# A change to a kernel

A Trainium2 kernel in raw Bass. Each change is traced through the code before it is run; then its result is given, and at the end why.

## The inputs

From the reference program:

~~~python
kernel_name = 'mk_early_fusion_d2_tok_img512_r4_1bf166'
~~~

The reference program's inputs, by name, type and shape:

~~~text
x: float32 [32, 3, 96, 96]
txt: float32 [32, 77, 128]
L0_tok_W_main: float32 [64, 768]
L0_tok_b_main: float32 [64]
L0_tok_W_sx: float32 [16, 768]
L0_tok_b_sx: float32 [16]
L0_tok_W_sy: float32 [16, 768]
L0_tok_b_sy: float32 [16]
L0_tok_ln_g: float32 [128]
L0_tok_ln_b: float32 [128]
L0_attn_qkv1_w: float32 [128, 384]
L0_attn_qkv2_w: float32 [128, 384]
L0_attn_proj_w: float32 [128, 128]
L0_attn_conv1_w: float32 [16, 6]
L0_attn_conv1_b: float32 [16]
L0_attn_conv2_w: float32 [4, 16]
L0_attn_conv2_b: float32 [4]
L0_attn_chain_logit: float32 []
L0_ffn_Wg: float32 [128, 8]
L0_ffn_W1: float32 [8, 128, 256]
L0_ffn_b1: float32 [8, 256]
L0_ffn_W2: float32 [8, 256, 128]
L0_ffn_b2: float32 [8, 128]
L1_attn_Wq: float32 [128, 128]
L1_attn_bq: float32 [128]
L1_attn_Wk: float32 [128, 128]
L1_attn_bk: float32 [128]
L1_attn_Wv: float32 [128, 128]
L1_attn_bv: float32 [128]
L1_attn_Wo: float32 [128, 128]
L1_attn_bo: float32 [128]
L1_attn_rel_k: float32 [137, 16]
L1_attn_rel_v: float32 [137, 16]
L1_ffn_router_w: float32 [128, 8]
L1_ffn_router_b: float32 [8]
L1_ffn_Wi: float32 [8, 128, 512]
L1_ffn_Wh: float32 [8, 128, 512]
L1_ffn_b: float32 [8, 512]
L1_ffn_Wo: float32 [8, 128, 128]
L1_ffn_bo: float32 [8, 128]
~~~

## The kernel

This version passes the check below. Parts that the changes do not touch are left out, as marked.

~~~python
from contextlib import ExitStack, contextmanager
import numpy as np
import concourse.bass as bass
from concourse import mybir
F32 = mybir.dt.float32
F16 = mybir.dt.float16
ALU = mybir.AluOpType
ACT = mybir.ActivationFunctionType
AX_X = mybir.AxisListType.X
B = 32
NT = 36
TX = 77
N = NT + TX
D = 128
# ... lines 15 to 19 left out
class Steps:
    def __init__(self, engine, sem, loop=0, per=0):
        self.engine, self.sem, self.base, self.per, self.n = engine, sem, loop * per, per, 0
    def done(self, instruction):
        instruction.then_inc(self.sem, 1)
        self.n += 1
        self.engine.wait_ge(self.sem, self.base + self.n)
    def close(self):
        assert self.n == self.per, (self.n, self.per)
class Phase:
# ... lines 30 to 37 left out
    def sb(self, name, shape, dtype=F32):
        return self.ctx.enter_context(self.nc.sbuf_tensor(f"{self.name}_{name}", shape, dtype))
    def sem(self, name):
        self.sems.append(self.nc.alloc_semaphore(f"{self.name}_{name}"))
        return self.sems[-1]
# ... lines 43 to 46 left out
def signal(engine, instruction, sem, count):
    instruction.then_inc(sem, 1)
    engine.wait_ge(sem, count)
def after(engine, sem, count):
    if count > 0:
        engine.wait_ge(sem, count)
def ln_tiles(ph, tag, parts):
    return {n: ph.sb(f"{tag}_{n}", [parts, B, 6] if n == "stats" else [parts, B])
            for n in ("stats", "sum", "diff", "var", "std", "rstd", "offset")}
def ln_variance(dve, steps, t, images, var_ready):
    st = t["stats"][:, images]
    dve.tensor_tensor(t["sum"][:, images], st[:, :, 1], st[:, :, 4], ALU.add).then_inc(steps.sem, 1)
    dve.tensor_tensor(t["diff"][:, images], st[:, :, 1], st[:, :, 4], ALU.subtract).then_inc(steps.sem, 1)
    steps.n += 2
    steps.done(dve.tensor_tensor(t["var"][:, images], st[:, :, 2], st[:, :, 5], ALU.add))
    steps.done(dve.scalar_tensor_tensor(t["diff"][:, images], t["diff"][:, images], D / 4.0, t["diff"][:, images], ALU.mult, ALU.mult))
    dve.tensor_tensor(t["var"][:, images], t["diff"][:, images], t["var"][:, images], ALU.add).then_inc(var_ready, 1)
def ln_scale(dve, steps, t, images, scale_ready):
# ... lines 65 to 78 stand in the diff
        with ph.block() as block:
            @block.vector
            def _(dve):
                steps = Steps(dve, s["dve_step"])
                def statistics(g, which):
                    for i in which:
                        dve.bn_stats(t["stats"][:, M * g + i, :], h[:, M * g + i, :]).then_inc(s["stats_done"], 1)
                def scale(g):
                    dve.wait_ge(s["std_ready"], g + 1)
                    ln_scale(dve, steps, t, images(g), s["scale_ready"])
                    dve.wait_ge(s["scale_ready"], g + 1)
                    for b in range(M * g + BY_ACT, M * g + M):
                        dve.tensor_scalar(hn[:, b, :], h[:, b, :], t["rstd"][:, b:b + 1], t["offset"][:, b:b + 1],
                                          ALU.mult, ALU.add).then_inc(s["by_dve"], 1)
                for g in range(G):
                    statistics(g, range(0, 3))
                    if g:
                        scale(g - 1)
                    statistics(g, range(3, M))
                    dve.wait_ge(s["stats_done"], M * (g + 1))
                    ln_variance(dve, steps, t, images(g), s["var_ready"])
# ... lines 100 to 105 stand in the diff
                        if i < BY_ACT:
                            pe.wait_ge(s["by_act"], BY_ACT * g + i + 1)
                        else:
                            pe.wait_ge(s["by_dve"], BY_DVE * g + i - BY_ACT + 1)
# ... lines 110 to 115 stand in the diff
                    act.wait_ge(s["var_ready"], g + 1)
                    act.activation(t["std"][:, images(g)], t["var"][:, images(g)], ACT.Sqrt, bias=eps[0:N], scale=1.0 / D)\
                       .then_inc(s["std_ready"], 1)
                root(0)
                for g in range(G):
                    act.wait_ge(s["scale_ready"], g + 1)
                    for b in range(M * g, M * g + BY_ACT):
                        act.activation(hn[:, b, :], h[:, b, :], ACT.Identity, bias=t["offset"][:, b:b + 1],
                                       scale=t["rstd"][:, b:b + 1]).then_inc(s["by_act"], 1)
                    if g + 1 < G:
                        root(g + 1)
                    for k in range(2 * g, 2 * g + 2):
                        act.wait_ge(s["turned"], k + 1)
                        act.activation(hT[:, 4 * k:4 * k + 4, :], ps[:, k, 0:4 * N].rearrange("p (b n) -> p b n", n=N),
                                       ACT.Copy).then_inc(s["moved"], 1)
                act.wait_ge(s["moved"], B // 4)
def front(nc, h, hT, ps, ident, eps, dram, next_loads, w_chain, next_in):
    CW, M, G, PARTS = 14, 8, B // 8, 4
    COLS = M * NT
    with Phase(nc, "front") as ph:
        sb = ph.sb
        xv, xh = sb("xv", [128, 3, B * 6, CW]), sb("xh", [128, 3, B, CW, 6])
        w_main, w_x, w_y = sb("w_main", [128, 2, 3, 64]), sb("w_x", [128, PARTS, 3, 32]), sb("w_y", [128, PARTS, 3, 32])
        bias, gain, shift = sb("bias", [D, 1]), sb("gain", [NT, D]), sb("shift", [NT, D])
# ... lines 140 to 146 stand in the diff
        txt_in = [ph.sem(f"txt_in{g}") for g in range(G)]
        def images(g):
            return slice(M * g, M * g + M)
        with ph.block() as block:
            @block.sync
            def _(sp):
                sp.dma_start(w_x[:], dram["tok_w_x"]).then_inc(s["weights_in"], 16)
                for g in range(G):
                    rows = slice(6 * M * g, 6 * M * (g + 1))
                    sp.dma_start(xv[:, :, rows, :], dram["x_v"][:, :, rows, :]).then_inc(x_in[g], 16)
                    if g == 0:
                        sp.dma_start(w_y[:], dram["tok_w_y"]).then_inc(s["weights_in"], 16)
# ... lines 159 to 167 stand in the diff
                sp.dma_start(w_chain[:], dram["la_chain"].partition_broadcast(N)).then_inc(next_in, 16)
            @block.tensor
            def _(pe):
                def embed(g, steps):
                    for i in steps:
# ... lines 173 to 183 left out
                    if last:
                        mm.then_inc(s["tokens_made"], 1)
                def turn_tokens(g):
                    pe.wait_ge(s["tokT_ready"], g + 1)
                    after(pe, s["tok_normed"], M * (g - 1))
                    for i in range(M):
                        tr = pe.transpose(ps[0:NT, 2 + 2 * (g % 2) + i // 4, i % 4 * D:(i % 4 + 1) * D],
                                          tokT[:, g % 2, i * NT:(i + 1) * NT], ident[:])
                    tr.then_inc(s["tok_turned"], 1)
                def turn_rows(g):
                    for half in range(2):
                        after(pe, s["hT_ready"], 2 * (g - 1) + half + 1)
                        for i in range(4 * half, 4 * half + 4):
# ... lines 197 to 203 stand in the diff
                    embed(g, range(0, 3))
# ... lines 205 to 215 stand in the diff
                    act.wait_ge(s["tokens_made"], g + 1)
                    after(act, s["tok_turned"], g - 1)
                    act.activation(tokT[:, g % 2], ps[:, g % 2, 0:COLS], ACT.Identity, bias=bias[:]).then_inc(s["tokT_ready"], 1)
                def root(g, t, parts, var, std):
                    act.wait_ge(s[var], g + 1)
                    act.activation(t["std"][:, images(g)], t["var"][:, images(g)], ACT.Sqrt, bias=eps[0:parts], scale=1.0 / D)\
                       .then_inc(s[std], 1)
                def norm_tokens(g):
                    act.wait_ge(s["tok_scale"], g + 1)
                    after(act, s["h_ready"], g - 1)
                    for i in range(M):
                        b = M * g + i
                        act.activation(tok[:, g % 2, i, :], ps[0:NT, 2 + 2 * (g % 2) + i // 4, i % 4 * D:(i % 4 + 1) * D], ACT.Identity,
                                       bias=tok_ln["offset"][:, b:b + 1], scale=tok_ln["rstd"][:, b:b + 1]).then_inc(s["tok_normed"], 1)
                def norm_rows(g):
                    act.wait_ge(s["row_scale"], g + 1)
                    after(act, s["row_turned"], 2 * (g - 1))
                    for i in range(M):
                        b = M * g + i
                        act.activation(hn[:, g % 2, i, :], h[:, b, :], ACT.Identity, bias=row_ln["offset"][:, b:b + 1],
                                       scale=row_ln["rstd"][:, b:b + 1]).then_inc(s["row_normed"], 1)
                def move_rows(g):
                    for half in range(2):
                        act.wait_ge(s["row_turned"], 2 * g + half + 1)
# ... lines 240 to 246 stand in the diff
                    norm_tokens(g)
                    if g + 1 < G:
                        move_tokens(g + 1)
# ... lines 250 to 257 stand in the diff
            @block.vector
            def _(dve):
                tok_steps, row_steps = Steps(dve, s["tok_step"]), Steps(dve, s["row_step"])
                def tok_stats(g):
                    dve.wait_ge(s["tok_turned"], g + 1)
                    for i in range(M):
                        dve.bn_stats(tok_ln["stats"][:, M * g + i, :],
                                     ps[0:NT, 2 + 2 * (g % 2) + i // 4, i % 4 * D:(i % 4 + 1) * D]).then_inc(s["tok_stats"], 1)
                    dve.wait_ge(s["tok_stats"], M * (g + 1))
# ... lines 267 to 269 left out
                def gains(g):
                    dve.wait_ge(s["tok_normed"], M * (g + 1))
                    x = tok[:, g % 2]
                    dve.tensor_tensor(x, x, gain[:].unsqueeze(1).broadcast_to([NT, M, D]), ALU.mult).then_inc(s["gained"], 1)
                def shifts(g):
# ... lines 275 to 281 stand in the diff
                        ln_variance(dve, tok_steps, tok_ln, images(g), s["tok_var"])
                    if g:
                        dve.wait_ge(s["h_ready"], g)
                        dve.wait_ge(txt_in[g - 1], 16)
                        row_stats(g - 1, range(0, 3))
                    if g < G:
                        dve.wait_ge(s["tok_std"], g + 1)
                        ln_scale(dve, tok_steps, tok_ln, images(g), s["tok_scale"])
# ... lines 290 to 300 left out
def logic_attention(nc, h, hT, ps, ident, eps, dram):
    W = H * N
    R, G, C = 16, 7, 6
# ... lines 304 to 306 left out
    CA, CB, GA, X, Y = 0, 2, 4, 6, 7
    SCORED = (1, 3, 4, 6)
    maps = nc.dram_tensor("la_maps", (SAVED, N, C, W), F32, kind="Internal").ap()
    with Phase(nc, "la") as ph:
        sb = ph.sb
# ... lines 312 to 323 left out
        consts_in = ph.sem("consts_in")
# ... lines 325 to 332 left out
        gate = sb("gate", [N, 4, W])
        diff, soft = sb("diff", [N, W]), sb("soft", [N, W])
        mix, ET = sb("mix", [N, 2, W]), sb("ET", [N, W])
        T, ych, yT = sb("T", [N, D]), sb("ych", [128, 4, N]), sb("yT", [128, N])
# ... lines 337 to 343 left out
        s = {n: ph.sem(n) for n in names}
        ring = [ph.sem(f"ring{i}") for i in range(RING)]
        left_in = [ph.sem(f"left_in{i}") for i in range(2)]
        S_saved, ln_saved = ([ph.sem(f"{n}{i}") for i in range(2)] for n in ("S_saved", "ln_saved"))
        gates_in = [ph.sem(f"gates_in{i}") for i in range(2)]
# ... lines 349 to 367 left out
        with ph.block() as block:
# ... lines 369 to 431 left out
            def _(pool):
                pool.memset(left[:], 0.0).then_inc(s["zeroed"], 1)
                for p in PERIODS:
# ... lines 435 to 440 left out
                    if ok(c):
                        after(pool, s["soft_ready"], c)
                        pool.tensor_tensor(diff[:], S[:, c % 4, 1], S[:, c % 4, 0], ALU.subtract).then_inc(s["diff_ready"], 1)
# ... lines 444 to 446 left out
                    if ok(z):
                        for i in range(2):
# ... lines 449 to 451 left out
                            pool.tensor_tensor(by_head(P[:, z % 2, i]), by_head(S[:, z % 4, i]), per_head(top[:, i]),
                                               ALU.subtract).then_inc(s["shifted"], 1)
# ... lines 454 to 458 left out
            def _(pe):
# ... lines 460 to 516 left out
                def values(f):
                    pe.wait_ge(s["S_out"], 2 * min(f + 2, B))
                    pe.matmul(ps[0:N, X, 0:2 * D], hT[:, f, :], w_v[:], start=True, stop=True).then_inc(s["V_made"], 1)
# ... lines 520 to 545 left out
                def chain(b):
                    pe.wait_ge(s["T_ready"], b + 1)
                    attend(X, T[:], PT[:, 0]).then_inc(s["chain_made"], 1)
# ... lines 549 to 563 left out
                pe.wait_ge(consts_in, ALL_IN)
# ... lines 565 to 597 left out
            def _(act):
# ... lines 599 to 624 left out
                def raise_scores(z):
                    act.wait_ge(s["shifted"], 2 * z + 2)
# ... lines 627 to 631 left out
                def softplus(c):
                    act.wait_ge(s["abs_raised"], c + 1)
                    act.activation(soft[:], soft[:], ACT.Ln, bias=one[0:N]).then_inc(s["soft_logged"], 1)
                def log_product(f, i):
# ... lines 636 to 639 left out
                    act.activation(two(to), banks((CB, CA)[i]), ACT.Ln, bias=tiny[0:N]).then_inc(s["ln_ready"], 1)
                act.wait_ge(consts_in, ALL_IN)
# ... lines 642 to 671 left out
            def _(dve):
# ... lines 673 to 687 left out
                def straight_scores(z, i):
# ... lines 689 to 695 left out
                    dve.tensor_reduce(top[:, i], by_head(x), AX_X, ALU.max).then_inc(s["top_ready"], 1)
                def mixing(m, i):
                    A = mix[:, m % 2]
                    S1, S2, chain = S[:, m % 4, 0], S[:, m % 4, 1], Cr[:, m % 3]
                    if i == 1:
# ... lines 701 to 703 left out
                        done = dve.scalar_tensor_tensor(A, gate[:, 2], -0.5, gate[:, 0], ALU.mult, ALU.add)
                    elif i == 2:
                        dve.wait_ge(s["soft_ready"], m + 1)
                        done = dve.scalar_tensor_tensor(soft[:], gate[:, 1], 1.0, soft[:], ALU.add, ALU.mult)
                    elif i == 3:
                        done = dve.scalar_tensor_tensor(chain, gate[:, 3], 1.0, chain, ALU.add, ALU.mult)
                    elif i == 4:
                        dve.wait_ge(s["mix_step"], 5 * m + 3)
                        done = dve.scalar_tensor_tensor(A, A, 0.5, S2, ALU.add, ALU.mult)
                    elif i == 5:
                        dve.wait_ge(s["mix_step"], 5 * m + 4)
                        done = dve.scalar_tensor_tensor(A, S1, 2.0, A, ALU.mult, ALU.add)
                    done.then_inc(s["mix_step"], 1)
# ... lines 717 to 719 left out
                def mix_sum(m):
                    A = mix[:, m % 2]
# ... lines 722 to 724 left out
                    dve.tensor_reduce(mix_top[:], by_head(A), AX_X, ALU.max).then_inc(s["mix_top_step"], 1)
                def mix_shift(m):
                    A = by_head(mix[:, m % 2])
                    dve.wait_ge(s["mix_top_step"], 2 * m + 2)
                    dve.tensor_tensor(A, A, per_head(mix_top[:]), ALU.subtract).then_inc(s["mixed"], 1)
# ... lines 730 to 750 left out
                def transported(f):
                    dve.wait_ge(s["T_made"], f + 1)
                    after(dve, s["chain_made"], f)
                    dve.tensor_scalar(T[:], ps[0:N, X, 0:D], w_chain[:], None, ALU.mult).then_inc(s["T_ready"], 1)
# ... lines 755 to 774 left out
                dve.wait_ge(consts_in, ALL_IN)
# ... lines 776 to 816 left out
def expert_choice(nc, h, hT, ps, ident, eps, dram):
    E, F, TOP, PLACES = 8, 256, 2 * N // 8, 32
    HALF, Q = B // 2, 4
    GROUPS = HALF // Q
    with Phase(nc, "ec") as ph:
        sb = ph.sb
        hn = sb("hn", [N, B, D])
        w_gate = sb("w_gate", [D, E])
# ... lines 825 to 841 stand in the diff
        left, best = sb("left", [128, 2, N]), sb("best", [128, 2, 4, 8])
        above, equal, rank = sb("above", [128, 2, N]), sb("equal", [128, 2, N]), sb("rank", [128, 2, N])
        room, ones = sb("room", [128, 2]), sb("ones", [128, N])
        hot, weighted = sb("hot", [N, 2, E, Q, PLACES]), sb("weighted", [N, 2, E, Q, PLACES])
        chosen_x = sb("chosen_x", [D, 2, E, HALF, PLACES])
# ... lines 847 to 853 stand in the diff
        def images(q):
            return slice(Q * q, Q * q + Q)
        with ph.block() as block:
            @block.tensor
            def _(pe):
                def gather(q):
                    pe.wait_ge(s["hot_ready"], q + 1)
                    after(pe, s["chosen_x_ready"], q)
                    for i in range(Q):
                        mm = pe.matmul(ps[:, i // 2, i % 2 * 256:(i % 2 + 1) * 256], hn[:, Q * q + i, :], hot[:, q % 2, :, i, :],
                                       start=True, stop=True)
                    mm.then_inc(s["gathered"], 1)
                def turn(q):
                    pe.wait_ge(s["weighted_ready"], q + 1)
                    after(pe, s["back_ready"], q)
                    for e in range(E):
                        tr = pe.transpose(ps[:, 2 + e // HB, e % HB * N:(e % HB + 1) * N],
                                          weighted[:, q % 2, e].rearrange("p i s -> p (i s)"), ident[0:N, 0:N])
                    tr.then_inc(s["turned"], 1)
# ... lines 873 to 888 left out
                def put_back(q):
# ... lines 890 to 894 left out
                    after(pe, s["added"], q if q < 5 else q - 1)
                    for e in range(E):
                        for i in range(Q):
                            rows_of = slice(32 * i, 32 * i + 32)
# ... lines 899 to 908 stand in the diff
                                      ident[0:N, 0:N])
                tr.then_inc(s["rows_made"], 1)
                for k in range(2):
                    pe.wait_ge(s["chosen"], k + 1)
                    pe.transpose(ps[0:N, 6 + k, 0:128], rank[:, k, :], ident[:]).then_inc(s["turned_back"], 1)
                pe.wait_ge(s["place_ready"], 2)
# ... lines 915 to 930 left out
            def _(act):
# ... lines 932 to 936 left out
                def raise_hidden(n):
                    for c in range(2):
                        act.wait_ge(s["hid_made"], 2 * n + c + 1)
                        after(act, s["out_made"], n - 1)
                        act.activation(hid[:, n % 2, c, :, 0:TOP], ps[:, 4 + c, 0:HALF * TOP].rearrange("p (i s) -> p i s", s=TOP),
                                       ACT.Gelu, bias=b1[:, n % E, c:c + 1]).then_inc(s["hid_ready"], 1)
                act.wait_ge(s["shifted"], 1)
                act.activation(gate[:], gate[:], ACT.Exp).then_inc(s["raised"], 1)
# ... lines 945 to 952 left out
            def _(dve):
                steps = Steps(dve, s["dve_step"])
                def one_hot(q):
# ... lines 956 to 959 left out
                    signal(dve, dve.tensor_tensor(x, place[:, images(q), :].rearrange("p i e -> p e i").unsqueeze(3).broadcast_to(shape),
                                                  place_no[:].unsqueeze(1).unsqueeze(1).broadcast_to(shape), ALU.is_equal),
                           s["hot_ready"], q + 1)
                    after(dve, s["turned"], q - 1)
                    dve.tensor_tensor(weighted[:, q % 2], x, gate[:, images(q), :].rearrange("p i e -> p e i").unsqueeze(3).broadcast_to(shape),
                                      ALU.mult).then_inc(s["weighted_ready"], 1)
                def take_back(q):
                    dve.wait_ge(s["turned"], q + 1)
                    dve.tensor_copy(back[:, q].rearrange("p (k e) n -> p k (e n)", k=2), ps[:, 2:4, 0:HB * N]).then_inc(s["back_ready"], 1)
                def take_result(n):
                    k, e = n // E, n % E
                    dve.wait_ge(s["out_made"], n + 1)
                    dve.tensor_tensor(result[:, GROUPS * k:GROUPS * (k + 1), e, :], ps[:, 6 + n % 2, :].rearrange("p (g d) -> p g d", d=D),
                                      b2[:, e, :].unsqueeze(1).broadcast_to([128, GROUPS, D]), ALU.add).then_inc(s["out_ready"], 1)
                def add(q):
                    bank = 4 if q in (5, 7) else 0
                    dve.wait_ge(s["put_back"], q + 1)
                    part = h[:, images(q), :]
# ... lines 978 to 987 stand in the diff
                signal(dve, dve.tensor_tensor(gate[:], gate[:], inv[:].unsqueeze(2).broadcast_to(wide), ALU.mult), s["gate_ready"], 1)
                dve.wait_ge(s["rows_made"], 1)
                steps.done(dve.tensor_copy(rows[:], ps[:, 1, 0:2 * N].rearrange("p (k n) -> p k n", k=2)))
                steps.done(dve.tensor_copy(left[:], rows[:]))
                for k in range(2):
                    for r in range(TOP // 8):
                        steps.done(dve.max(best[:, k, r, :], left[:, k, :]))
                        steps.done(dve.match_replace(left[:, k, :], best[:, k, r, :], left[:, k, :], -1.0))
                    steps.done(dve.max(best[:, k, TOP // 8, :], left[:, k, :]))
                    last = best[:, k, TOP // 8, TOP % 8 - 1:TOP % 8]
                    steps.done(dve.tensor_scalar(above[:, k, :], rows[:, k, :], last, None, ALU.is_gt))
                    steps.done(dve.tensor_scalar(equal[:, k, :], rows[:, k, :], last, None, ALU.is_equal))
                    steps.done(dve.tensor_reduce(room[:, k:k + 1], above[:, k, :], AX_X, ALU.add))
                    steps.done(dve.tensor_scalar(room[:, k:k + 1], room[:, k:k + 1], -1.0, float(TOP), ALU.mult, ALU.add))
                    steps.done(dve.tensor_tensor_scan(rank[:, k, :], ones[:], equal[:, k, :], 0.0, ALU.mult, ALU.add))
                    steps.done(dve.scalar_tensor_tensor(equal[:, k, :], rank[:, k, :], room[:, k:k + 1], equal[:, k, :],
                                                        ALU.is_le, ALU.mult))
                    steps.done(dve.tensor_tensor(above[:, k, :], above[:, k, :], equal[:, k, :], ALU.add))
                    steps.done(dve.tensor_tensor_scan(rank[:, k, :], ones[:], above[:, k, :], 0.0, ALU.mult, ALU.add))
                    dve.tensor_tensor(rank[:, k, :], rank[:, k, :], above[:, k, :], ALU.mult).then_inc(s["chosen"], 1)
                for k in range(2):
                    dve.wait_ge(s["turned_back"], k + 1)
# ... lines 1010 to 1027 left out
def relative_attention(nc, h, hT, ps, ident, dram):
    J = 2 * N - 1
    W = H * N
# ... lines 1031 to 1036 left out
    with Phase(nc, "ra") as ph:
        sb = ph.sb
# ... lines 1039 to 1059 left out
        s = {n: ph.sem(n) for n in names}
# ... lines 1061 to 1066 left out
        def by_bank(x):
# ... lines 1068 to 1070 left out
        with ph.block() as block:
            @block.sync
            def _(sp):
                for tile, name in loads:
                    sp.dma_start(tile[:], dram[name]).then_inc(s["consts_in"], 16)
                for tile, name in rows:
                    sp.dma_start(tile[:], dram[name].partition_broadcast(N)).then_inc(s["consts_in"], 16)
                sp.wait_ge(s["scores_made"], B)
# ... lines 1079 to 1082 left out
            def _(pool):
                pool.wait_ge(s["consts_in"], ALL_IN)
                pool.tensor_tensor(h[:], h[:], b_out[:].unsqueeze(1).broadcast_to([N, B, D]), ALU.add).then_inc(s["bias_added"], 1)
                for b in range(B):
                    pool.wait_ge(s["inv_ready"], b + 1)
                    zb = by_head(z[:, b % 4])
                    pool.tensor_tensor(zb, zb, inv[:, b % 2].unsqueeze(2).broadcast_to([N, H, N]), ALU.mult).then_inc(s["normed"], 1)
            @block.tensor
            def _(pe):
# ... lines 1092 to 1111 left out
                def scores(b):
                    if b >= 1:
                        pe.wait_ge(s["shifted"], b)
# ... lines 1115 to 1123 left out
                    mm.then_inc(s["scores_made"], 1)
                def turn(b):
# ... lines 1126 to 1131 left out
                    tr.then_inc(s["turned"], 1)
# ... lines 1133 to 1174 left out
                pe.wait_ge(s["consts_in"], ALL_IN)
# ... lines 1176 to 1217 left out
            def _(act):
                act.wait_ge(s["consts_in"], ALL_IN)
# ... lines 1220 to 1229 left out
                for b in range(B + 2):
                    if b < B:
                        act.wait_ge(s["shifted"], b + 1)
                        act.activation(z[:, b % 4], z[:, b % 4], ACT.Exp).then_inc(s["raised"], 1)
                    if b >= 2:
                        act.wait_ge(s["turned"], b - 1)
# ... lines 1236 to 1252 left out
            def _(dve):
                def largest(b):
                    dve.wait_ge(s["scores_made"], b + 1)
                    x = ps[0:N, 0:4, 0:2 * N].rearrange("p j (t n) -> p j t n", t=2)
                    signal(dve, dve.tensor_reduce(top[:, b % 2].rearrange("p (j t) -> p j t", t=2), x, AX_X, ALU.max), s["top_step"], b + 1)
                    if b >= 4:
                        dve.wait_ge(s["turned"], b - 3)
                    for j in (0,):
                        dve.tensor_tensor(z[:, b % 4].rearrange("p (j t n) -> p j t n", j=4, t=2), x,
                                          top[:, b % 2].rearrange("p (j t) -> p j t", t=2).unsqueeze(3).broadcast_to([N, 4, 2, N]),
                                          ALU.subtract).then_inc(s["shifted"], 1)
                def sums(b):
                    dve.wait_ge(s["raised"], b + 1)
# ... lines 1266 to 1284 left out
                dve.wait_ge(s["consts_in"], ALL_IN)
                dve.tensor_scalar(q_bias[:], q_scale[:], b_q[:], None, ALU.mult).then_inc(s["bias_set"], 1)
                for c in range(B // Q4):
# ... lines 1288 to 1290 left out
                    dve.tensor_tensor(V[:, Q4 * c:Q4 * c + Q4, :], ps[0:N, bank + 2, :].rearrange("p (b d) -> p b d", d=D),
                                      b_v[:].unsqueeze(1).broadcast_to([N, Q4, D]), ALU.add).then_inc(s["kv_ready"], 1)
# ... lines 1293 to 1318 left out
def lstm_experts(nc, h, hT, ps, ident, eps, dram, out):
    E, K, T = 8, 2, B
# ... lines 1321 to 1323 left out
    PASSES = ((0, 0), (0, 1), (1, 0))
    m_dram = nc.dram_tensor("ls_masks", (T * E * K, NP), F16, kind="Internal").ap()
    w_dram = nc.dram_tensor("ls_weights", (T * E * K, N), F32, kind="Internal").ap()
    halves = (slice(0, N - 1), slice(N - 1, N))
# ... lines 1328 to 1341 stand in the diff
        mask, wmask = sb("mask", [N, T, E, K]), sb("wmask", [N, T, E, K])
        turned_m, turned_w = sb("turned_m", [128, 4, NP], F16), sb("turned_w", [128, 4, N])
        bias = sb("bias", [D, E, 4])
        w_out, b_out = sb("w_out", [D, E, D]), sb("b_out", [E * K, D])
# ... lines 1346 to 1348 left out
        hT_parts = sb("hT_parts", [D, T, 2, NP], F16)
        xm = sb("xm", [D, 2, E, K, 2, NP], F16)
        gates = sb("gates", [D, 2, 3, 2 * C])
        cells = sb("cells", [D, P, 2, 2 * C])
        prod = sb("prod", [D, 2, 2 * C])
# ... lines 1354 to 1360 stand in the diff
        s = {n: ph.sem(n) for n in names}
        choices_in, weights_in = ([s[f"{n}_in{k}"] for k in range(2)] for n in ("choices", "weights"))
        wide = [N, T, E]
# ... lines 1364 to 1372 stand in the diff
                    sp.wait_ge(s["turned_ready"], i + 1)
                    sp.dma_start(rows.rearrange("(k p) n -> p k n", p=128), turned[:]).then_inc(s["turned_stored"], 16)
                def masks(t):
                    k = t % 2
                    if t >= 2:
                        sp.wait_ge(s["xm_ready"], P * (t - 1))
                    sp.dma_start(m_all[:, k].rearrange("p e k n -> p (e k n)"),
                                 m_dram[t * E * K:(t + 1) * E * K, :].rearrange("r n -> (r n)").partition_broadcast(D)
                                 ).then_inc(choices_in[k], 16)
                def weights(t):
# ... lines 1383 to 1387 left out
                    sp.dma_start(w_all[:, k].rearrange("p e c -> p (e c)"),
                                 w_dram[rows, :].rearrange("r n -> (r n)").partition_broadcast(D)).then_inc(weights_in[k], 16)
                    sp.dma_start(w_row[:, k], w_dram[rows, :]).then_inc(weights_in[k], 16)
# ... lines 1391 to 1394 left out
                sp.wait_ge(s["turned_stored"], 32)
# ... lines 1396 to 1400 left out
                for t in range(2, T):
                    if t + 1 < T:
# ... lines 1403 to 1405 left out
                result(T - 2)
                result(T - 1)
                sp.wait_ge(s["rows_out"], 32 * T)
            @block.tensor
            def _(pe):
                def outputs(t):
                    pe.wait_ge(s["hc_ready"], P * (t + 1))
                    if t:
                        pe.wait_ge(s["y_added"], t)
# ... lines 1415 to 1424 stand in the diff
                        tr = pe.transpose(ps[:, i, k * N:(k + 1) * N], m[:, 8 * k:8 * k + 8].rearrange("p t e k -> p (t e k)"),
                                          ident[0:N, 0:N])
                    tr.then_inc(s["turned_made"], 1)
                pe.wait_ge(s["turned_ready"], 2)
                pe.wait_ge(s["w_in_low"], 1)
                for t in range(T):
                    for e in range(E):
# ... lines 1432 to 1450 left out
                        if e == 3 and t:
                            if t == 1:
                                pe.wait_ge(s["consts_in"], 48)
                                pe.wait_ge(weights_in[0], 32)
# ... lines 1455 to 1457 left out
            def _(act):
                def turn(i, dst):
                    act.wait_ge(s["turned_made"], i + 1)
                    act.activation(dst, ps[:, i, 0:4 * N].rearrange("p (k n) -> p k n", k=4), ACT.Copy).then_inc(s["turned_ready"], 1)
                def gate(n, j):
# ... lines 1463 to 1476 left out
                act.activation(by_part[:, 0, :, 0:N], hT[:], ACT.Copy).then_inc(s["hT_high"], 1)
                act.wait_ge(w_in_loaded, 16)
                act.activation(w_in_parts[:, 0], w_in[:], ACT.Copy).then_inc(s["w_in_high"], 1)
                act.wait_ge(w_rec_loaded, 16)
                act.activation(w_rec_parts[:, 0], w_rec[:], ACT.Copy).then_inc(s["w_rec_high"], 1)
                act.wait_ge(s["gap_ready"], 1)
                act.activation(ratio[:], ratio[:], ACT.Exp).then_inc(s["ratio_ready"], 1)
# ... lines 1484 to 1486 left out
                act.wait_ge(s["consts_in"], 48)
# ... lines 1488 to 1505 left out
            def _(dve):
                steps = Steps(dve, s["dve_step"])
# ... lines 1508 to 1524 left out
                def weigh(q):
                    t, p = q // P, q % P
                    dve.wait_ge(weights_in[t % 2], 32 * (t // 2 + 1))
# ... lines 1528 to 1532 left out
                def low_part(q):
# ... lines 1534 to 1536 left out
                    dve.tensor_tensor(pair[1], state[:], pair[0], ALU.subtract).then_inc(s["low_ready"], 1)
# ... lines 1538 to 1551 left out
                    dve.tensor_tensor(cells[:, p, 1], prod[:, 0], prod[:, 1], ALU.add).then_inc(s["cell_ready"], 1)
                def add_outputs(t):
                    dve.wait_ge(s["y_made"], t + 1)
                    dve.tensor_tensor(h[:, t, :], ps[0:N, 7, 0:D], h[:, t, :], ALU.add).then_inc(s["y_added"], 1)
                signal(dve, dve.memset(turned_m[:, :, N:NP], 0.0), s["zero_set"], 1)
# ... lines 1557 to 1566 stand in the diff
                    steps.done(dve.tensor_tensor(pick[:], logit[:], best[:, k, :].unsqueeze(2).broadcast_to(wide), ALU.is_equal))
                    steps.done(dve.tensor_tensor(pick[:], pick[:], order[:].unsqueeze(1).broadcast_to(wide), ALU.mult))
                    steps.done(dve.tensor_reduce(late[:], pick[:], AX_X, ALU.max))
                    picked = dve.tensor_tensor(chosen, pick[:], late[:].unsqueeze(2).broadcast_to(wide), ALU.is_equal)
                    if k == 1:
                        signal(dve, picked, s["masks_ready"], 1)
                    else:
                        steps.done(picked)
                        steps.done(dve.tensor_scalar(pick[:], chosen, -1e38, None, ALU.mult))
                        steps.done(dve.tensor_tensor(logit[:], logit[:], pick[:], ALU.add))
                signal(dve, dve.tensor_tensor(ratio[:], best[:, 1, :], best[:, 0, :], ALU.subtract), s["gap_ready"], 1)
                dve.wait_ge(s["hT_high"], 1)
                signal(dve, dve.tensor_tensor(by_part[:, 1, :, 0:N], hT[:], by_part[:, 0, :, 0:N], ALU.subtract), s["hT_low"], 1)
                dve.wait_ge(s["ratio_ready"], 1)
                steps.done(dve.tensor_scalar(late[:], ratio[:], 1.0, None, ALU.add))
                steps.done(dve.reciprocal(weight[:, 0, :], late[:]))
                steps.done(dve.tensor_tensor(weight[:, 1, :], ratio[:], weight[:, 0, :], ALU.mult))
                for k in range(K):
                    w = dve.tensor_tensor(wmask[:, :, :, k], mask[:, :, :, k], weight[:, k, :].unsqueeze(2).broadcast_to(wide), ALU.mult)
                    if k == 1:
                        w.then_inc(s["masks_ready"], 1)
                dve.wait_ge(s["w_in_high"], 1)
                dve.tensor_tensor(w_in_parts[:, 1], w_in[:], w_in_parts[:, 0], ALU.subtract).then_inc(s["w_in_low"], 1)
# ... lines 1590 to 1592 left out
                dve.tensor_tensor(w_rec_parts[:, 1], w_rec[:], w_rec_parts[:, 0], ALU.subtract).then_inc(s["w_rec_low"], 1)
# ... lines 1594 to 1611 left out
def build(nc, dram, out):
    with ExitStack() as ctx:
        def sb(name, shape):
            return ctx.enter_context(nc.sbuf_tensor(name, shape, F32))
        h = sb("h", [N, B, D])
        hT = sb("hT", [D, B, N])
        ident = sb("ident", [128, 128])
        eps = sb("eps", [128, 1])
        ps = ctx.enter_context(nc.psum_tensor("ps", [128, 8, BANK], F32))
        const_in = ctx.enter_context(nc.semaphore("const_in"))
        eps_set = ctx.enter_context(nc.semaphore("eps_set"))
        with nc.Block() as block:
            @block.sync
            def _(sp):
                sp.dma_start(ident[:], dram["ident"]).then_inc(const_in, 16)
                sp.wait_ge(const_in, 16)
            @block.vector
            def _(dve):
                dve.memset(eps[:], LN_EPS).then_inc(eps_set, 1)
# ... lines 1631 to 1636 left out
def host_layout(a):
# ... lines 1638 to 1707 left out
    gate = [0, 1, 3, 2]
# ... lines 1709 to 1719 left out
    dram = {k: nc.dram_tensor("in_" + k, v.shape, F32, kind="ExternalInput").ap() for k, v in arrays.items()}
# ... lines 1721 to 1724 left out
~~~

## The check

Each version is built for the chip and then run in the instruction-level simulator with its race detector on. The run must end, and the outputs must be finite and agree with the reference within bounds. A version can fail by a data race, a semaphore race, a deadlock, NaN or inf, wrong values, a read of memory that it has not written, or a refusal by the build. The simulator fills memory that was never written with NaN and refuses most reads of bytes that still belong to an earlier tile. The race detector takes semaphore waits and drains, with what follows from them, as order. Queue order serves between TensorE's matmuls and transposes, except in the row-tile case below; on another engine it does not order a compute instruction's write after an earlier compute instruction's read, whatever the distance. It also counts as data races, when nothing orders them, two engines on one PSUM bank and 32-partition quadrant, reads included; two matmuls from different row tiles of one tiling mode into one bank and quadrant; and two Pool instructions in which different Q7 cores both read or both write the same 16 partitions, the cores being counted from each operand's start partition. A wait on an engine's compute instruction covers its earlier compute instructions. Most reads of SBUF or PSUM bytes last written under another tensor's name are refused, padding included.

## Change 1, to the kernel above

~~~diff
--- before.py
+++ after.py
@@ -65,14 +65,16 @@
     steps.done(dve.reciprocal(t["rstd"][:, images], t["std"][:, images]))
     dve.scalar_tensor_tensor(t["offset"][:, images], t["sum"][:, images], -0.5, t["rstd"][:, images], ALU.mult, ALU.mult)\
        .then_inc(scale_ready, 1)
-def norm_and_turn(nc, name, h, hT, ps, ident, eps, hn=None):
+def scores_of(ps):
+    return ps[0:N, :, 4 * N:4 * N + 32].rearrange("p k (i e) -> p k i e", e=8)
+def norm_and_turn(nc, name, h, hT, ps, ident, eps, hn=None, gate=None, gate_in=None, gate_count=0):
     M, G, BY_ACT = 8, B // 8, 6
     BY_DVE = M - BY_ACT
     with Phase(nc, name) as ph:
         if hn is None:
             hn = ph.sb("hn", [N, B, D])
         t = ln_tiles(ph, "ln", N)
-        names = "stats_done var_ready std_ready scale_ready dve_step by_act by_dve turned moved".split()
+        names = "stats_done var_ready std_ready scale_ready dve_step by_act by_dve turned moved gated".split()
         s = {n: ph.sem(n) for n in names}
         def images(g):
             return slice(M * g, M * g + M)
@@ -100,6 +102,17 @@
                 scale(G - 1)
             @block.tensor
             def _(pe):
+                def gate_products(g):
+                    if g == 0:
+                        pe.wait_ge(gate_in, gate_count)
+                    for k in range(2 * g, 2 * g + 2):
+                        pe.wait_ge(s["moved"], k + 1)
+                        for i in range(4):
+                            mm = pe.matmul(ps[0:N, k, 4 * N + 8 * i:4 * N + 8 * i + 8], hT[:, 4 * k + i, :], gate[:],
+                                           start=True, stop=True)
+                    mm.then_inc(s["gated"], 1)
+                    if g == G - 1:
+                        pe.wait_ge(s["gated"], G)
                 for g in range(G):
                     for i in range(M):
                         b = M * g + i
@@ -110,6 +123,10 @@
                         tr = pe.transpose(ps[:, b // 4, (b % 4) * N:(b % 4 + 1) * N], hn[:, b, :], ident[0:N, 0:N])
                         if b % 4 == 3:
                             tr.then_inc(s["turned"], 1)
+                    if gate is not None and g:
+                        gate_products(g - 1)
+                if gate is not None:
+                    gate_products(G - 1)
             @block.scalar
             def _(act):
                 def root(g):
@@ -140,7 +157,7 @@
         tokT, tok = sb("tokT", [D, 2, COLS]), sb("tok", [NT, 2, M, D])
         hn = sb("hn", [N, 2, M, D])
         tok_ln, row_ln = ln_tiles(ph, "tok", NT), ln_tiles(ph, "row", N)
-        names = ("weights_in tokens_made tokT_ready tok_turned tok_stats tok_var tok_std tok_scale tok_normed gained h_ready "
+        names = ("weights_in small_in tokens_made tokT_ready tok_turned tok_stats tok_var tok_std tok_scale tok_normed gained h_ready "
                  "row_stats row_var row_std row_scale row_normed row_turned hT_ready tok_step row_step").split()
         s = {n: ph.sem(n) for n in names}
         x_in = [ph.sem(f"x_in{g}") for g in range(G)]
@@ -159,9 +176,9 @@
                         sp.dma_start(w_main[:], dram["tok_w_main"]).then_inc(s["weights_in"], 16)
                     sp.dma_start(xh[:, :, images(g)], dram["x_h"][:, :, images(g)]).then_inc(x_in[g], 16)
                     if g == 0:
-                        sp.dma_start(bias[:], dram["tok_bias"]).then_inc(s["weights_in"], 16)
-                        sp.dma_start(gain[:], dram["tok_gain"].partition_broadcast(NT)).then_inc(s["weights_in"], 16)
-                        sp.dma_start(shift[:], dram["tok_shift"].partition_broadcast(NT)).then_inc(s["weights_in"], 16)
+                        sp.dma_start(bias[:], dram["tok_bias"]).then_inc(s["small_in"], 16)
+                        sp.dma_start(gain[:], dram["tok_gain"].partition_broadcast(NT)).then_inc(s["small_in"], 16)
+                        sp.dma_start(shift[:], dram["tok_shift"].partition_broadcast(NT)).then_inc(s["small_in"], 16)
                     sp.dma_start(h[NT:N, images(g), :], dram["txt"][images(g)].rearrange("b t d -> t b d")).then_inc(txt_in[g], 16)
                 for tile, name in next_loads:
                     sp.dma_start(tile[:], dram[name]).then_inc(next_in, 16)
@@ -197,7 +214,7 @@
                             pe.wait_ge(s["row_normed"], M * g + i + 1)
                             tr = pe.transpose(ps[:, 6 + half, i % 4 * N:(i % 4 + 1) * N], hn[:, g % 2, i, :], ident[0:N, 0:N])
                         tr.then_inc(s["row_turned"], 1)
-                pe.wait_ge(s["weights_in"], 96)
+                pe.wait_ge(s["weights_in"], 48)
                 for g in range(G):
                     pe.wait_ge(x_in[g], 32)
                     after(pe, s["tokT_ready"], g - 1)
@@ -205,11 +222,10 @@
                     if g:
                         turn_tokens(g - 1)
                     embed(g, range(3, 12))
-                    if g >= 2:
-                        turn_rows(g - 2)
+                turn_rows(0)
                 turn_tokens(G - 1)
-                turn_rows(G - 2)
-                turn_rows(G - 1)
+                for g in range(1, G):
+                    turn_rows(g)
             @block.scalar
             def _(act):
                 def move_tokens(g):
@@ -240,7 +256,8 @@
                         b = M * g + 4 * half
                         act.activation(hT[:, b:b + 4, :], ps[:, 6 + half, 0:4 * N].rearrange("p (b n) -> p b n", n=N),
                                        ACT.Copy).then_inc(s["hT_ready"], 1)
-                act.wait_ge(s["weights_in"], 96)
+                act.preload_act_table_set("sqrt_and_others")
+                act.wait_ge(s["small_in"], 48)
                 move_tokens(0)
                 for g in range(G):
                     root(g, tok_ln, NT, "tok_var", "tok_std")
@@ -250,8 +267,10 @@
                     if g:
                         root(g - 1, row_ln, N, "row_var", "row_std")
                         norm_rows(g - 1)
-                        move_rows(g - 1)
+                    if g >= 2:
+                        move_rows(g - 2)
                 root(G - 1, row_ln, N, "row_var", "row_std")
+                move_rows(G - 2)
                 norm_rows(G - 1)
                 move_rows(G - 1)
                 act.wait_ge(s["hT_ready"], 2 * G)
@@ -275,7 +294,7 @@
                     dve.wait_ge(s["gained"], g + 1)
                     dve.tensor_tensor(h[0:NT, images(g), :], tok[:, g % 2], shift[:].unsqueeze(1).broadcast_to([NT, M, D]),
                                       ALU.add).then_inc(s["h_ready"], 1)
-                dve.wait_ge(s["weights_in"], 96)
+                dve.wait_ge(s["small_in"], 48)
                 for g in range(G + 1):
                     if g < G:
                         tok_stats(g)
@@ -825,17 +844,17 @@
         w1, b1 = sb("w1", [D, E, F]), sb("b1", [128, E, 2])
         w2, b2 = sb("w2", [128, E, 2, D]), sb("b2", [128, E, D])
         place_no = sb("place_no", [N, PLACES])
-        consts_in = ph.sem("consts_in")
+        consts_in, gate_in = ph.sem("consts_in"), ph.sem("gate_in")
         with ph.block() as block:
             @block.sync
             def _(sp):
-                sp.dma_start(w_gate[:], dram["ec_w_gate"]).then_inc(consts_in, 16)
+                sp.dma_start(w_gate[:], dram["ec_w_gate"]).then_inc(gate_in, 16)
                 sp.dma_start(place_no[:], dram["ec_place_no"].partition_broadcast(N)).then_inc(consts_in, 16)
                 sp.dma_start(b1[:], dram["ec_b1"]).then_inc(consts_in, 16)
                 sp.dma_start(w1[:], dram["ec_w1"]).then_inc(consts_in, 16)
                 sp.dma_start(w2[:], dram["ec_w2"]).then_inc(consts_in, 16)
                 sp.dma_start(b2[:].rearrange("p e d -> p (e d)"), dram["ec_b2"].partition_broadcast(128)).then_inc(consts_in, 16)
-        norm_and_turn(nc, "ec_norm", h, hT, ps, ident, eps, hn)
+        norm_and_turn(nc, "ec_norm", h, hT, ps, ident, eps, hn, w_gate, gate_in, 16)
         gate, place = sb("gate", [N, B, E]), sb("place", [N, B, E])
         peak, total, inv = sb("peak", [N, B]), sb("total", [N, B]), sb("inv", [N, B])
         rows = sb("rows", [128, 2, N])
@@ -847,7 +866,7 @@
         back = sb("back", [128, 2 * GROUPS, E, N])
         hid = sb("hid", [128, 2, 2, HALF, PLACES])
         result = sb("result", [128, 2 * GROUPS, E, D])
-        names = ("scores_made shifted raised gate_ready rows_made chosen turned_back place_ready hot_ready weighted_ready "
+        names = ("shifted raised gate_ready rows_made chosen turned_back place_ready hot_ready weighted_ready "
                  "gathered chosen_x_ready turned back_ready hid_zero hid_made hid_ready out_made out_ready put_back added dve_step").split()
         s = {n: ph.sem(n) for n in names}
         wide = [N, B, E]
@@ -899,10 +918,7 @@
                             mm = pe.matmul(ps[0:N, bank + i, 0:D], back[rows_of, q, e, :], result[rows_of, q, e, :],
                                            start=(e == 0), stop=(e == E - 1))
                     mm.then_inc(s["put_back"], 1)
-                pe.wait_ge(consts_in, 96)
-                for b in range(B):
-                    mm = pe.matmul(ps[0:N, 0, b * E:(b + 1) * E], hT[:, b, :], w_gate[:], start=True, stop=True)
-                mm.then_inc(s["scores_made"], 1)
+                pe.wait_ge(consts_in, 80)
                 pe.wait_ge(s["gate_ready"], 1)
                 for k in range(2):
                     tr = pe.transpose(ps[:, 1, k * N:(k + 1) * N], gate[:, k * HALF:(k + 1) * HALF, :].rearrange("p b e -> p (b e)"),
@@ -978,10 +994,10 @@
                     dve.tensor_tensor(part, ps[0:N, bank:bank + Q, 0:D], part, ALU.add).then_inc(s["added"], 1)
                 steps.done(dve.memset(ones[:], 1.0))
                 dve.memset(hid[:], 0.0).then_inc(s["hid_zero"], 1)
-                dve.wait_ge(s["scores_made"], 1)
-                scores = ps[0:N, 0, 0:B * E].rearrange("p (b e) -> p b e", e=E)
-                steps.done(dve.tensor_reduce(peak[:], scores, AX_X, ALU.max))
-                dve.tensor_tensor(gate[:], scores, peak[:].unsqueeze(2).broadcast_to(wide), ALU.subtract).then_inc(s["shifted"], 1)
+                scores, by_bank = scores_of(ps), peak[:].rearrange("p (k i) -> p k i", i=4)
+                steps.done(dve.tensor_reduce(by_bank, scores, AX_X, ALU.max))
+                dve.tensor_tensor(gate[:].rearrange("p (k i) e -> p k i e", i=4), scores,
+                                  by_bank.unsqueeze(3).broadcast_to([N, B // 4, 4, E]), ALU.subtract).then_inc(s["shifted"], 1)
                 dve.wait_ge(s["raised"], 1)
                 steps.done(dve.tensor_reduce(total[:], gate[:], AX_X, ALU.add))
                 steps.done(dve.reciprocal(inv[:], total[:]))
@@ -1328,14 +1344,17 @@
     with Phase(nc, "ls") as ph:
         sb = ph.sb
         w_in, w_rec = sb("w_in", [D, E, 4, D]), sb("w_rec", [D, E, 4, D])
-        w_in_loaded, w_rec_loaded = ph.sem("w_in_loaded"), ph.sem("w_rec_loaded")
+        w_route, b_route, order = sb("w_route", [D, E]), sb("b_route", [N, E]), sb("order", [N, E])
+        w_in_loaded, w_rec_loaded, route_in = ph.sem("w_in_loaded"), ph.sem("w_rec_loaded"), ph.sem("route_in")
         with ph.block() as block:
             @block.sync
             def _(sp):
+                sp.dma_start(w_route[:], dram["ls_w_route"]).then_inc(route_in, 16)
+                sp.dma_start(b_route[:], dram["ls_b_route"].partition_broadcast(N)).then_inc(route_in, 16)
+                sp.dma_start(order[:], dram["ls_order"].partition_broadcast(N)).then_inc(route_in, 16)
                 sp.dma_start(w_in[:], dram["ls_w_in"]).then_inc(w_in_loaded, 16)
                 sp.dma_start(w_rec[:], dram["ls_w_rec"]).then_inc(w_rec_loaded, 16)
-        norm_and_turn(nc, "ls_norm", h, hT, ps, ident, eps)
-        w_route, b_route, order = sb("w_route", [D, E]), sb("b_route", [N, E]), sb("order", [N, E])
+        norm_and_turn(nc, "ls_norm", h, hT, ps, ident, eps, gate=w_route, gate_in=route_in, gate_count=48)
         logit, pick = sb("logit", [N, T, E]), sb("pick", [N, T, E])
         best, late = sb("best", [N, K, T]), sb("late", [N, T])
         ratio, weight = sb("ratio", [N, T]), sb("weight", [N, K, T])
@@ -1354,7 +1373,7 @@
         tc, state = sb("tc", [D, 2 * C]), sb("state", [D, 2 * C])
         state_parts = sb("state_parts", [D, 2, E, C], F16)
         wh, hc = sb("wh", [D, 2, K, N]), sb("hc", [D, E, N])
-        names = ("route_in consts_in logits_made gap_ready ratio_ready masks_ready turned_made turned_ready turned_stored "
+        names = ("consts_in gap_ready ratio_ready masks_ready turned_made turned_ready turned_stored "
                  "hT_high hT_low w_in_high w_in_low w_rec_high w_rec_low choices_in0 choices_in1 weights_in0 weights_in1 "
                  "zero_set xm_ready gates_made gates_ready products_ready cell_ready tc_ready state_ready high_ready low_ready "
                  "wh_ready hc_ready y_made y_added rows_out dve_step").split()
@@ -1364,9 +1383,6 @@
         with ph.block() as block:
             @block.sync
             def _(sp):
-                sp.dma_start(w_route[:], dram["ls_w_route"]).then_inc(s["route_in"], 16)
-                sp.dma_start(b_route[:], dram["ls_b_route"].partition_broadcast(N)).then_inc(s["route_in"], 16)
-                sp.dma_start(order[:], dram["ls_order"].partition_broadcast(N)).then_inc(s["route_in"], 16)
                 for tile, name in ((bias, "ls_bias"), (w_out, "ls_w_out"), (b_out, "ls_b_out")):
                     sp.dma_start(tile[:], dram[name]).then_inc(s["consts_in"], 16)
                 for i, (rows, turned) in enumerate(((m_dram, turned_m), (w_dram, turned_w))):
@@ -1415,10 +1431,6 @@
                     for e in range(E):
                         pe.matmul(ps[0:N, 7, 0:D], hc[:, e], w_out[:, e, :], start=(e == 0), stop=False)
                     pe.matmul(ps[0:N, 7, 0:D], w_row[:, t % 2], b_out[:], start=False, stop=True).then_inc(s["y_made"], 1)
-                pe.wait_ge(s["route_in"], 48)
-                for b in range(T):
-                    mm = pe.matmul(ps[0:N, 6, b * E:(b + 1) * E], hT[:, b, :], w_route[:], start=True, stop=True)
-                mm.then_inc(s["logits_made"], 1)
                 for i, m in enumerate((mask, wmask)):
                     pe.wait_ge(s["masks_ready"], i + 1)
                     for k in range(4):
@@ -1557,10 +1569,9 @@
                 signal(dve, dve.memset(hT_parts[:, :, :, N:NP], 0.0), s["zero_set"], 2)
                 signal(dve, dve.memset(cells[:], 0.0), s["zero_set"], 3)
                 by_part = hT_parts[:].rearrange("p t i n -> p i t n")
-                dve.wait_ge(s["route_in"], 48)
-                dve.wait_ge(s["logits_made"], 1)
-                steps.done(dve.tensor_tensor(logit[:], ps[0:N, 6, 0:T * E].rearrange("p (t e) -> p t e", e=E),
-                                             b_route[:].unsqueeze(1).broadcast_to(wide), ALU.add))
+                dve.wait_ge(route_in, 48)
+                steps.done(dve.tensor_tensor(logit[:].rearrange("p (k i) e -> p k i e", i=4), scores_of(ps),
+                                             b_route[:].unsqueeze(1).unsqueeze(1).broadcast_to([N, T // 4, 4, E]), ALU.add))
                 for k in range(K):
                     chosen = mask[:, :, :, k]
                     steps.done(dve.tensor_reduce(best[:, k, :], logit[:], AX_X, ALU.max))
~~~

### Trace

1. Hunks in order.
 - New `scores_of(ps)`: columns 452 to 483 of all 8 banks. `norm_and_turn` gains `gate`, `gate_in`, `gate_count` and semaphore `gated`.
 - `norm_and_turn`, PE: `gate_products(g)` writes banks 2g and 2g+1, called one group late and once at the end.
 - `front`: `small_in` takes bias, gain and shift; `weights_in` now has w_x, w_y, w_main. The waits become 48 (PE on weights, ACT and DVE on small).
 - `front`, PE: `turn_rows` moves later. ACT: `move_rows` runs one group later, plus a table preload.
 - `expert_choice`: `w_gate` on `gate_in`, `consts_in` total 80, the score matmuls and `scores_made` removed, DVE reads `scores_of`.
 - `lstm_experts`: w_route, b_route and order allocated and loaded before the norm on `route_in`; logits matmuls and `logits_made` removed, DVE reads `scores_of`.

2. Geometry. N = 113, so the transposes fill columns 0 to 451 of a bank and the products fill 452 + 8i to 459 + 8i, i = 0..3, ending at 483 < 512. Stationary `hT[:, 4k+i, :]` is [128, 113], moving `gate[:]` is [128, 8], output [113, 8] in fp32. Legal for TensorE, and in one bank.

3. Does `start=True` spoil the bank's other columns? The Trainium skill's PSUM page says a first matmul clears bits over bank × quadrants, and not data. Each product is a complete group (`start=True, stop=True`), so no later accumulate depends on a cleared bit. The four products keep separate columns.

4. PE against ACT on a bank. ACT reads bank k in `act.activation(hT[:, 4 * k:4 * k + 4, :], ps[:, k, 0:4 * N]...)` with `.then_inc(s["moved"], 1)`. PE does `pe.wait_ge(s["moved"], k + 1)` before touching bank k. Values: g=0 waits 1, 2 (banks 0, 1); g=2 waits 5, 6; g=3 waits 7, 8 (banks 6, 7). The same wait orders the `hT` read after ACT's write. Meanwhile ACT can only be on a later bank. Both hazards close on that wait.

5. Can the new PE waits form a cycle? PE g=0 transposes raise `turned` to 2. PE g=1 transposes need `by_act` 7 and up, issued by ACT in its g=1 trip, after its own `moved` 1 and 2, which need only `turned` 1 and 2. Then `gate_products(0)` finds moved ≥ 2. ACT's g=1 wait for turned 3 and 4 is fed by transposes placed before `gate_products(0)`. ACT's `root(2)` needs only DVE, and DVE waits on nothing from PE. The last trip: turned 8 precedes `gate_products(3)`, whose waits 7 and 8 are met by ACT's last two copies. No cycle. `gated` reaches 4 and PE waits for 4, so the products are complete before the block ends.

6. Callers without a gate: both calls are guarded by `gate is not None`; `gated` merely stays 0.

7. `front` counts. w_x, w_y and w_main give 48 on `weights_in`, PE's wait; bias, gain and shift give 48 on `small_in`. ACT reads `bias` in `move_tokens` after its wait, DVE reads gain and shift after its own. Every wait asks for a full total, so no partial completion satisfies it.

8. `front` order, G = 4. PE: embed 0; embed 1 around turn_tokens(0); embed 2 around turn_tokens(1); embed 3 around turn_tokens(2); turn_rows(0); turn_tokens(3); turn_rows(1), (2), (3). ACT by trips:
 - g=1: norm_tokens(1), move_tokens(2), norm_rows(0).
 - g=2: norm_tokens(2), move_tokens(3), norm_rows(1), move_rows(0).
 - g=3: norm_tokens(3), norm_rows(2), move_rows(1).
 - tail: move_rows(2), norm_rows(3), move_rows(3).

9. Does that order deadlock? turn_tokens(2) needs tokT_ready 3 (ACT g=1) and tok_normed 8. turn_rows(0) needs row_normed 1..8 from ACT g=1. move_tokens(3) needs tokens_made 4 (embed 3, before turn_rows(0)) and tok_turned 2. ACT's move_rows(0) needs row_turned 1 and 2, from turn_rows(0). turn_tokens(3) needs tokT_ready 4 and tok_normed 16, both in ACT before move_rows(0). ACT g=3 needs tok_var 4 through turn_tokens(3), which needs nothing later. norm_rows(2) needs row_turned 2; move_rows(1) needs turn_rows(1), which needs row_normed 16 and hT_ready 1, 2, both from g=2. move_rows(2) needs turn_rows(2): row_normed 24 (g=3) and hT_ready 3, 4. norm_rows(3) needs row_turned 4, turn_rows(3) needs hT_ready 5, 6. Every feeder is earlier; the order runs through.

10. Slots in `front`. norm_rows(3) rewrites `hn` slot 1 after row_turned 4, i.e. turn_rows(1) complete. turn_rows(g) rewrites bank 6+half after hT_ready 2(g-1)+half+1, exactly the previous copy from that bank. The later moves do not weaken either wait.

11. `act.preload_act_table_set("sqrt_and_others")` touches no tile. The Trainium skill's ScalarE page names that set. Whether the builder has the method is not visible; it stays a residual risk.

12. `expert_choice`, removed waits. Removing scores_made took consts ordering from DVE's first reads. Those reads are PSUM, `peak` and `gate`, no constants. PE still does `pe.wait_ge(consts_in, 80)`, five DMAs at 16, before `rows_made`, and DVE waits `rows_made` before the shown place work; ACT's `b1` read follows `hid_made`. `w_gate` is covered by `gate_in` 16. Other waits on consts_in in omitted lines cannot be seen.

13. Bank conflicts there: DVE reads all 8 banks, while PE's first write waits `gate_ready` 1, signalled after both reads. ACT first waits `shifted` 1, then works on SBUF `gate`. The products themselves ended in the preceding block behind `gated` 4.

14. Shapes: reduce input [113, 8, 4, 8] to `by_bank` [113, 8, 4]; the subtract uses the same four-dimensional form, as `largest` does in relative attention. One PSUM input and one SBUF input. Image 4k+i matches `hT` and `peak`'s "(k i)", so values are those of the old matmuls.

15. `lstm_experts`: three DMAs make 48 on `route_in`; PE waits 48 in `gate_products(0)`, DVE waits 48 before `b_route` and later `order`. DVE's logits read precedes `masks_ready` 1, PE's first wait there, so PE cannot enter banks 0 or 1 early. ACT's shown early instructions read hT and weights in SBUF. The broadcast b_route to [113, 8, 4, 8] repeats over images, as before. The three tiles add 96 bytes during the norm, and nothing to the later total.

16. Weighing: no race, cycle or wrong index follows from the printed lines. The riskiest new access is the product written into a bank that ACT has just read, closed by `pe.wait_ge(s["moved"], k + 1)`. The preload method and unseen consts_in waits remain small doubts. The forecast is a pass.

Verdict before the run: it passes the check (chance of passing: 88 in 100).

### Result

The version passed the check.

## Why change 1 passed

A near version deadlocked:

~~~text
DeadlockException: Deadlock detected!
simulate(): machine quiescent with 20 timeline(s) still parked — deadlock:
  core 0 I-287: parked on SemWait { wait: SyncWait { sync_type: semaphore, id: 106, ant_name: Some("front_tokT_ready"), wait_mode: sem_ge_imm, wait_value: Some(4), wait_reg: None }, receive_overhead_ns: 12 }
  core 0 I-411: parked on SemWait { wait: SyncWait { sync_type: semaphore, id: 120, ant_name: Some("front_row_turned"), wait_mode: sem_ge_imm, wait_value: Some(1), wait_reg: None }, receive_overhead_ns: 8 }
[cut]
~~~

From that version to this one:

~~~diff
--- before.py
+++ after.py
@@ -223,6 +223,7 @@
                         turn_tokens(g - 1)
                     embed(g, range(3, 12))
+                turn_rows(0)
                 turn_tokens(G - 1)
-                for g in range(G):
+                for g in range(1, G):
                     turn_rows(g)
             @block.scalar
@@ -267,6 +268,8 @@
                         root(g - 1, row_ln, N, "row_var", "row_std")
                         norm_rows(g - 1)
-                        move_rows(g - 1)
+                    if g >= 2:
+                        move_rows(g - 2)
                 root(G - 1, row_ln, N, "row_var", "row_std")
+                move_rows(G - 2)
                 norm_rows(G - 1)
                 move_rows(G - 1)
~~~

The risky part of this change is the new order of row transposes and row copies in `front`, where TensorE and ScalarE wait on each other.

In the near version TensorE ran `turn_tokens(G - 1)` before any `turn_rows`, while ScalarE called `move_rows(g - 1)` in trip g. With G = 4, ScalarE's trip 1 stopped in `move_rows(0)` at `row_turned` 1, which only `turn_rows(0)` raises. TensorE stood ahead of that call in `turn_tokens(3)`, at `pe.wait_ge(s["tokT_ready"], g + 1)`, value 4. Only `move_tokens(3)` raises it to 4, and that is ScalarE's trip 2. The message prints exactly these waits: I-287 on `front_tokT_ready` 4 and I-411 on `front_row_turned` 1.

The passing version cuts the cycle twice. `turn_rows(0)` stands before `turn_tokens(G - 1)`. Under `if g >= 2:`, `move_rows(g - 2)` puts `move_rows(0)` after `move_tokens(3)`. By the printed lines either edit alone would break this cycle (not run).

The rule comes from the code: each engine issues in program order, so a wait must not stand before the work that leads to its own increment. The new gate products are kept apart from ScalarE's copies by `pe.wait_ge(s["moved"], k + 1)`.

On a chip. No chip run of this version is shown, and a pass in the simulator leaves that open.

The trace in hindsight. The forecast was right. Step 9 decided it: it placed `move_tokens(3)` before `move_rows(0)`, and found both feeders of `turn_tokens(3)`, tokT_ready 4 and tok_normed 16, ahead of that copy.

Step 4 is loose, though not wrong about PSUM, in "ACT can only be on a later bank". After `moved` 8 ScalarE has no bank left, and after `moved` 2, 4 or 6 it may be on SBUF normalisation. The wait still closes the hazard.

Step 9's "Every feeder is earlier" rested partly on left-out VectorE lines, since `row_var` was not traced. Steps 12 and 15 leaned on left-out TensorE and ScalarE lines.

The result settles, for the build and simulator, step 11's doubt about `preload_act_table_set` and step 12's about unseen `consts_in` waits.

To carry over. When transposes and the copies that empty them are reordered across two in-order engines, list each engine's calls by trip and check that no wait stands ahead of the call that leads to its increment, here `turn_rows(0)` against `move_tokens(3)`.
